# A change to a kernel

A Trainium2 kernel in raw Bass. Each change is traced through the code before it is run; then its result is given, and at the end why.

## The inputs

From the reference program:

~~~python
kernel_name = 'mk_perceiver_d1_seqx_r8_4116b9'
~~~

The reference program's inputs, by name, type and shape:

~~~text
x: float32 [4, 128, 128]
ctx_1024: float32 [4, 2048, 128]
mask_BxS2_bf1: bool [4, 2048]
L0_xattn_ln1_s: float32 [128]
L0_xattn_ln1_b: float32 [128]
L0_xattn_lnc_s: float32 [128]
L0_xattn_lnc_b: float32 [128]
L0_xattn_Wq: float32 [128, 1024]
L0_xattn_Wkv: float32 [128, 2048]
L0_xattn_null_kv: float32 [2, 64]
L0_xattn_Wo: float32 [1024, 128]
L0_xattn_lno_s: float32 [128]
L0_xattn_lno_b: float32 [128]
L0_attn_Wq: float32 [128, 128]
L0_attn_bq: float32 [128]
L0_attn_Wk: float32 [128, 128]
L0_attn_bk: float32 [128]
L0_attn_Wv: float32 [128, 128]
L0_attn_bv: float32 [128]
L0_attn_Wo: float32 [128, 128]
L0_attn_norm_w: float32 [8]
L0_ffn_ln_g: float32 [128]
L0_ffn_ln_b: float32 [128]
L0_ffn_attn_w: float32 [128, 128]
L0_ffn_attn_b: float32 [128]
L0_ffn_gate_w: float32 [128, 8]
L0_ffn_w1: float32 [8, 128, 512]
L0_ffn_b1: float32 [8, 512]
L0_ffn_w2: float32 [8, 512, 128]
L0_ffn_b2: float32 [8, 128]
L0_ffn_next_w: float32 [128, 128]
L0_ffn_next_b: float32 [128]
~~~

## The kernel

This version passes the check below. Parts that the changes do not touch are left out, as marked.

~~~python
from contextlib import ExitStack
import numpy as np
import concourse.bass as bass
from concourse import mybir
ALU = mybir.AluOpType
ACT = mybir.ActivationFunctionType
AX_X = mybir.AxisListType.X
F32 = mybir.dt.float32
F16 = mybir.dt.float16
U8 = mybir.dt.uint8
P = 128
B = 4
# ... lines 13 to 15 left out
H, DH = 16, 64
HT = H * DH // P
NHEADS = B * H
# ... lines 19 to 21 left out
QSCALE = H ** -0.5
# ... lines 23 to 35 left out
def build(nc, x, ctx_in, mask, Wq, Wkv, Wo, w1, w2, vectors, spread, squares, rope, out):
    with ExitStack() as ctx:
# ... lines 38 to 40 left out
        def S(name):
            if name not in sems:
                sems[name] = ctx.enter_context(nc.semaphore(name))
            return sems[name]
        cx = sb("cx", [P, NT, P])
        cs = sb("cs", [P, 3, 4, JT, P], F16)
        qh = sb("qh", [P, NHEADS * P], F16)
        ql = sb("ql", [P, NHEADS * P], F16)
        pw = sb("pw", [P, 4, UK])
        ph = sb("ph", [P, 2, NCTX], F16)
        pl = sb("pl", [P, 2, NCTX], F16)
        ring = sb("ring", [P, 6144])
        pT = ring[:, :].bitcast(F16).rearrange("p (s w t q) -> p s w t q", s=3, w=2, t=JT)
        absorb = sb("absorb", [P, H, P])
        wvo = sb("wvo", [P, H, P + 1])
# ... lines 56 to 58 left out
        def c_of(b, which):
            return cs[:, b % 3, which]
# ... lines 61 to 74 left out
        w_parts = [cxf[:, 2048 * k:2048 * (k + 1)].bitcast(F16) for k in range(4)]
# ... lines 76 to 86 left out
        ident16 = sb("ident16", [P, P], F16)
# ... lines 88 to 99 left out
        nullm = sb("nullm", [P, H])
# ... lines 101 to 125 left out
        pnull = sb("pnull", [P, NHEADS])
        rms = sb("rms", [P, 2 * DH])
        ps = ctx.enter_context(nc.psum_tensor("ps", [P, 8, 512], F32))
        psf = ps[:, :, :].rearrange("p a n -> p (a n)")
        REGION = [psf[:, 1024 * r:1024 * (r + 1)] for r in range(3)]
        PAIR4 = psf[:, 2048:3072]
        PAIR6 = psf[:, 3072:4096]
        SC = REGION[0:2]
        absf = absorb[:, :, :].rearrange("p h d -> p (h d)")
        qhf, qlf = qh[:, :].bitcast(F32), ql[:, :].bitcast(F32)
        def four(flat):
            return flat.rearrange("p (b n) -> p b n", b=B)
        yh, x1, u, x1u = (four(absf[:, 512 * k:512 * (k + 1)]) for k in range(4))
        uT, qk, cross = qhf[:, 0:512], qhf[:, 512:1536], qhf[:, 1536:2048]
        qk_r, qk_sq, val = qlf[:, 0:1024], qlf[:, 1024:1536], qlf[:, 1536:2048]
        vz = slot2[:, 0:2048]
        st_flat = slot2[:, 2048:4096]
        st = st_flat.bitcast(F16).rearrange("p (b s h c) -> p b s h c", b=B, s=2, h=H2)
        patt = [stage[:, k] for k in range(4)] + [pw[:, k, :] for k in range(2)]
        PATT = (0, 1, 2, 3, 4, 5, 0, 1)
        hb = pw[:, 0:2].rearrange("p a n -> p (a n)")
        hg = pw[:, 2:4].rearrange("p a n -> p (a n)")
        zT = phf[:, 0:512]
        w3, wh, x2 = (four(phf[:, 512 * k:512 * (k + 1)]) for k in range(1, 4))
        wnT, xaT, yT = plf[:, 0:512], plf[:, 512:1024], plf[:, 1536:2048]
        xah, xal = plf[:, 1024:1280].bitcast(F16), plf[:, 1280:1536].bitcast(F16)
        hgh, hgl = ring[:, 2048:3072].bitcast(F16), ring[:, 3072:4096].bitcast(F16)
        fo, fg, fin = (four(ring[:, 512 * k:512 * (k + 1)]) for k in range(3))
        rsy = sb("rsy", [P, 2])
        def stT(b):
            flat = (qhf, qlf)[b // 2][:, 2048 + 512 * (b % 2):2560 + 512 * (b % 2)]
            return flat.bitcast(F16).rearrange("p (s g n) -> p s g n", s=2, g=4)
        ST_BANK = (0, 1, 4, 2)
        S2 = (1, 2, 0, 1, 0, 1, 0, 1)
        Z_BANK = 5
        def scores2_of(hb_):
            return psf[:, 1024 * S2[hb_]:1024 * S2[hb_] + 1024]
        def by_parity(banks):
            return banks.rearrange("p (o j n) -> p o j n", o=2, n=P)
        def of_head(flat, h):
            return flat.rearrange("p (b h n) -> p h b n", b=B, h=H)[:, h]
        def o_bank(h):
            return 6 + h % 2
        def spare_bank(i):
# ... lines 170 to 176 stand in the diff
        ROOTS = {1: (5, 7), 2: (18, 19), 3: (34, 35)}
        CASTS = {1: (9, 11), 2: (23, 27), 3: (39, 43)}
        NORMED = {1: (2, 4), 2: (7, 10), 3: (13, 16)}
        def raw_of(k):
            return cxf[:, 1024 * (k % 2):1024 * (k % 2) + 1024] if k < 4 else stage[:, k % 4]
        def split_of(k):
            at, flat = 2048 * (k % 2), w_parts[(k // 2 + 1) % 4]
            return flat[:, at:at + 1024], flat[:, at + 1024:at + 2048]
        def expert_tile(k0, e, t):
            at = (e % 2 * FT + t) * P
            return [part[:, at:at + P] for part in split_of(k0 + e // 2)]
        block = ctx.enter_context(nc.Block())
        T, V, A, G = nc.tensor, nc.vector, nc.scalar, nc.gpsimd
        def batches(g):
            return range(*GROUPS[g])
        def columns(g, w):
            return slice(GROUPS[g][0] * w, GROUPS[g][1] * w)
        @block.sync
        def _(sp):
            sp.dma_start(vrow, vectors).then_inc(S("vec_in"), 16)
            sp.dma_start(wq[:, 512:1024], Wq[:, 512:1024]).then_inc(S("wq_in"), 16)
            first = ctx_in[0].rearrange("(p t) d -> p t d", p=P)
            sp.dma_start(cx[:, 0:JT // 2, :], first[:, 0:JT // 2, :]).then_inc(S("ctx_in0a"), 16)
            sp.dma_start(cx[:, JT // 2:JT, :], first[:, JT // 2:JT, :]).then_inc(S("ctx_in0b"), 16)
            sp.dma_start(mask8[:, :, :], mask.rearrange("b (p t) -> p b t", p=P)).then_inc(S("mask_in"), 16)
            sp.dma_start(aw_in, squares[M_AW:M_NEXT].rearrange("k p n -> p k n")).then_inc(S("aw_in"), 16)
            sp.dma_start(rowb[:, :], spread.partition_broadcast(P)).then_inc(S("row_in"), 16)
            for b in range(1, B):
                sp.dma_start(cx[:, b * JT:(b + 1) * JT, :],
                             ctx_in[b].rearrange("(p t) d -> p t d", p=P)).then_inc(S(f"ctx_in{b}"), 16)
            sp.dma_start(late_w[:, :, :], squares[M_NEXT:M_ATTN + 1].rearrange("k p n -> p k n")).then_inc(S("late_in"), 16)
            sp.dma_start(rp[:, :], rope).then_inc(S("late_in"), 16)
            def turn_hi(i):
                sp.wait_ge(S("ph_ready"), 2 * i + 2)
                if i >= 3:
                    sp.wait_ge(S("o_mm"), i - 2)
                sp.dma_start_transpose(pT[:, i % 3, 0], ph[:, i % 2, :]).then_inc(S(f"phT{i % 2}"), 16)
# ... lines 214 to 219 stand in the diff
                    sp.wait_ge(S("c0_lo"), 1)
                    sp.wait_ge(S("c0_lo1"), 2)
                elif k < 4:
                    sp.wait_ge(S("w_lo"), 2 * (k - 1))
                else:
                    sp.wait_ge(S("o_mm"), 2 * H)
                dst = raw_of(k)[:, 512 * half:512 * half + 512]
                if k < 4:
                    sp.dma_start(dst, w1[n]).then_inc(S(f"w_in{k % 4}"), 16)
                else:
                    sp.dma_start(dst.rearrange("p (t n) -> p t n", t=FT),
                                 w2[n - E].rearrange("(t p) n -> p t n", p=P)).then_inc(S(f"w_in{k % 4}"), 16)
# ... lines 232 to 237 stand in the diff
            o4 = out.rearrange("(m o) t d -> t o m d", o=2)
            for half in range(2):
                sp.wait_ge(S("fin"), half + 1)
                sp.dma_start(o4[:, half], fin[:, half::2]).then_inc(S("stored"), 16)
            sp.wait_ge(S("stored"), 32)
        @block.gpsimd
        def _(gp):
            n = [0]
            def step(ins):
                n[0] += 1
                ins.then_inc(S("gp_step"), 1)
                gp.wait_ge(S("gp_step"), n[0])
            step(G.memset(ident[:, :], 0.0))
            step(G.affine_select(out=ident[:, :], in_=ident[:, :], compare_op=ALU.not_equal, fill=1.0,
                                 base=0, pattern=[[-1, P]], channel_multiplier=1))
            step(G.tensor_copy(dmat[:, :], ident[:, :]))
            G.memset(dmat[0:1, 1:P], -1.0).then_inc(S("consts"), 1)
            step(G.memset(causal[:, :], 1.0))
            G.affine_select(out=causal[:, :], in_=causal[:, :], compare_op=ALU.is_ge, fill=0.0,
                            base=0, pattern=[[1, P]], channel_multiplier=-1).then_inc(S("causal"), 1)
            step(G.memset(wvo[:, :, P:P + 1], 0.0))
            step(G.memset(wvo[0:1, :, P:P + 1], 1.0))
            step(G.memset(mhalf[:, :], -0.5))
            G.tensor_copy(ident16[:, :], ident[:, :]).then_inc(S("ident16"), 1)
            gp.wait_ge(S("ctx_in0b"), 16)
            gp.wait_ge(S("c_scale"), 1)
            for t in range(14, JT):
                last = G.tensor_scalar(cx[:, t, :], cx[:, t, :], mv[:, t, 0:1], rmask[:, t:t + 1],
                                       op0=ALU.subtract, op1=ALU.mult)
            last.then_inc(S("c0_norm_gp"), 1)
            for k in range(2):
                gp.wait_ge(S("c0_hi1"), k + 1)
                tiles = slice(8 + 4 * k, 12 + 4 * k)
                G.tensor_tensor(c_of(0, 1)[:, tiles, 1:P], cx[:, tiles, 1:P], c_of(0, 0)[:, tiles, 1:P],
                                ALU.subtract).then_inc(S("c0_lo1"), 1)
            gp.wait_ge(S("wo_in"), 16)
            step(G.tensor_tensor(wo_sum[:, :, :], wo[:, 0:4, :], wo[:, 4:8, :], ALU.add))
            step(G.tensor_tensor(wo_sum[:, 0:2, :], wo_sum[:, 0:2, :], wo_sum[:, 2:4, :], ALU.add))
            G.tensor_tensor(wo_sum[:, 0, :], wo_sum[:, 0, :], wo_sum[:, 1, :], ALU.add).then_inc(S("wo_summed"), 1)
            def low_parts(i):
                if i >= 2:
                    gp.wait_ge(S(f"plT{i % 2}"), 16 * (i // 2))
                for half in range(2):
# ... lines 281 to 285 left out
            def ln_root(b, half):
                part = ln_col[:, b, 0, 8 * half:8 * half + 8]
                gp.wait_ge(S("ln_var"), 2 * (b - 1) + half + 1)
                G.tensor_tensor(part, part, mhalf[:, 0:8], ALU.pow).then_inc(S("ln_root"), 1)
# ... lines 290 to 310 left out
            def weight_lo_gp(n_):
# ... lines 312 to 314 left out
                part = slice(512 * half, 512 * half + 512)
                G.tensor_tensor(lo[:, part], raw_of(k)[:, part], hi[:, part], ALU.subtract).then_inc(S("w_lo_gp"), 1)
# ... lines 317 to 322 left out
            for i in range(NHEADS):
                low_parts(i)
                for b, when in ROOTS.items():
                    if i in when:
                        ln_root(b, when.index(i))
                if i in LOW_WEIGHTS_GP:
                    weight_lo_gp(LOW_WEIGHTS_GP.index(i))
# ... lines 330 to 339 left out
                if i in (52, 55):
                    gp.wait_ge(S("o_mm"), 3 * H)
                    half = (52, 55).index(i)
# ... lines 343 to 355 left out
        def _(act):
            act.dma_start(x_sb[:, :, :], x.rearrange("b t d -> t b d")).then_inc(S("x_in"), 16)
            act.dma_start(wq[:, 0:512], Wq[:, 0:512]).then_inc(S("wq_in"), 16)
            act.dma_start(wkv[:, 0:H * DH], Wkv[:, 0:H * DH]).then_inc(S("wk_in"), 16)
            act.dma_start(wkv[:, H * DH:], Wkv[:, H * DH:]).then_inc(S("wv_in"), 16)
# ... lines 361 to 379 left out
            def norm_first(t0, t1):
                for t in range(t0, t1):
                    last = A.activation(cx[:, t, :], cx[:, t, :], ACT.Identity, bias=nmr[:, t:t + 1], scale=rmask[:, t:t + 1])
                last.then_inc(S("c0_normed"), 1)
            def cast_first(count, t0, t1):
                act.wait_ge(S("c0_normed"), count)
                A.activation(c_of(0, 0)[:, t0:t1, 1:P], cx[:, t0:t1, 1:P], ACT.Copy).then_inc(S("c0_hi1"), 1)
# ... lines 387 to 401 left out
            A.activation(c_of(0, 2)[:, JT // 2:, :].rearrange("p t d -> p (t d)"), ps[:, 0, :].bitcast(F16),
# ... lines 403 to 408 left out
            query_hi(1, 4, 1)
            def value_output(k, banks):
                act.wait_ge(S("wvo_mm"), k + 1)
                A.activation(wvo[:, k * 8:(k + 1) * 8, 0:P].rearrange("p (j o) n -> p o j n", o=2),
                             by_parity(banks), ACT.Copy).then_inc(S("wvo_ready"), 1)
            def exps(i):
                act.wait_ge(S("m_ready"), i + 1)
                for half in range(2):
                    unit = 2 * i + half
                    if unit >= 4:
                        act.wait_ge(S("pl_ready"), unit - 3)
                    A.activation(pw[:, unit % 4, :], region(unit), ACT.Exp,
                                 bias=negm[:, i:i + 1]).then_inc(S("p32_ready"), 1)
                if i < 3:
                    query_hi(2 * i + 2, 5, i + 2)
                for half in range(2):
                    unit = 2 * i + half
                    act.wait_ge(S("p32_ready"), unit + 1)
                    if i >= 2 and half == 0:
                        act.wait_ge(S(f"phT{i % 2}"), 16 * (i // 2))
                    A.activation(ph[:, i % 2, half * UK:(half + 1) * UK], pw[:, unit % 4, :], ACT.Copy).then_inc(S("ph_ready"), 1)
            def null_exps(g):
                act.wait_ge(S("null_arg"), 4 * g + 4)
                A.activation(pnull[:, 4 * g:4 * g + 4], pnull[:, 4 * g:4 * g + 4], ACT.Exp).then_inc(S("pnull"), 1)
            def norm_tiles(b, t0, t1):
                if t0 in (0, 8):
                    act.wait_ge(S("ln_cols"), 2 * (b - 1) + t0 // 8 + 1)
                for t in range(t0, t1):
                    at = b * JT + t
                    last = A.activation(cx[:, at, :], cx[:, at, :], ACT.Identity, bias=ln_col[:, b, 1, t:t + 1],
                                        scale=ln_col[:, b, 0, t:t + 1])
                last.then_inc(S("c_normed"), 1)
            def hi_tiles(b, half):
                act.wait_ge(S("c_normed"), NORMED[b][half])
                t0 = 8 * half
                tiles = slice(b * JT + t0, b * JT + t0 + 8)
                if b == 1:
                    act.wait_ge(S("c0_mm"), 1)
                elif b == 3:
                    act.wait_ge(S("o_mm"), H)
                A.activation(c_of(b, 0)[:, t0:t0 + 8, 1:P], cx[:, tiles, 1:P], ACT.Copy).then_inc(S("c_cast"), 1)
                A.activation(c_of(b, 0)[:, t0:t0 + 8, 0:1], mless[:, tiles].unsqueeze(2), ACT.Copy).then_inc(S("c_cast"), 1)
            def den_column(b):
# ... lines 452 to 458 stand in the diff
                A.activation(raw_of(k), raw_of(k), ACT.Copy, scale=WSCALE).then_inc(S("w_scaled"), 1)
            def weight_hi(k):
                act.wait_ge(S(f"w_in{k % 4}"), 32 * (k // 4 + 1))
                if k < 6:
                    act.wait_ge(S("c_sub"), 4 * (k // 2 + 1))
                else:
                    act.wait_ge(S("w_lo"), 4)
                    act.wait_ge(S("w_lo_gp"), 4)
                if k >= 2:
                    act.wait_ge(S("w_scaled"), k - 1)
                A.activation(split_of(k)[0], raw_of(k), ACT.Copy, scale=1.0 if k >= 2 else WSCALE).then_inc(S("w_hi"), 1)
            def squares_of(g):
                act.wait_ge(S("qkv_ready"), g + 1)
                if g:
                    act.wait_ge(S("rms_var"), g)
                q = qk[:, columns(g, 2 * P)]
                A.activation(qk_sq[:, 0:q.shape[1]], q, ACT.Square).then_inc(S("qk_squared"), 1)
            def root_rms(g):
                act.wait_ge(S("rms_var"), g + 1)
                v = rms[:, columns(g, 2 * H2)]
                A.activation(v, v, ACT.Sqrt, bias=eps[:, 2:3], scale=1.0 / D2).then_inc(S("rms_sd"), 1)
            def one_over_rms(g):
                act.wait_ge(S("rms_var"), g + 1)
                v = rms[:, columns(g, 2 * H2)]
                A.activation(v, v, ACT.Ln, bias=eps[:, 2:3], scale=1.0 / D2).then_inc(S("rms_ln"), 1)
                act.wait_ge(S("rms_ln"), 1)
                A.activation(v, v, ACT.Exp, scale=-0.5).then_inc(S("rms_sd"), 1)
            def second_copies(g):
                act.wait_ge(S("st_hi"), g + 1)
                b2 = columns(g, 1)
                A.activation(st[:, b2, 0, :, 2 * D2:3 * D2], st[:, b2, 0, :, 0:D2], ACT.Copy).then_inc(S("st_copy"), 1)
                A.activation(st[:, b2, 1, :, D2:2 * D2], st[:, b2, 1, :, 0:D2], ACT.Copy).then_inc(S("st_copy"), 1)
            def values(g):
                act.wait_ge(S("val_ready"), g + 1)
                act.wait_ge(S("vz_clear"), 2)
                b2 = columns(g, 1)
                vz5 = vz.rearrange("p (b g x) -> p b g x", b=B, g=4)
                v5 = val.rearrange("p (b g j d) -> p b g j d", b=B, g=4, d=D2)
                for k in range(4):
                    A.activation(vz5[:, b2, :, k * (32 + D2):k * (32 + D2) + D2],
                                 v5[:, b2, :, k, :], ACT.Copy).then_inc(S("vz_ready"), 1)
            def square_pattern(hb_):
                act.wait_ge(S("s2_mm"), hb_ + 1)
# ... lines 502 to 507 left out
            for i in range(NHEADS):
# ... lines 509 to 515 left out
                if i in (0, 14, 30, 46):
                    den_column((0, 14, 30, 46).index(i))
# ... lines 518 to 520 left out
                for b, when in CASTS.items():
                    if i in when:
                        hi_tiles(b, when.index(i))
                if i in (29, 33, 45, 47, 49, 53):
                    weight_scale(2 + (29, 33, 45, 47, 49, 53).index(i))
                elif i in (14, 16, 31, 34, 46, 48, 51, 55):
                    weight_hi((14, 16, 31, 34, 46, 48, 51, 55).index(i))
# ... lines 528 to 548 left out
            A.activation(stT(2).rearrange("p s g n -> p (s g n)"), ps[:, ST_BANK[2], :].bitcast(F16),
# ... lines 550 to 575 left out
        def _(dve):
# ... lines 577 to 625 left out
            step(V.memset(c_of(0, 1)[:, :, 0:1], 0.0))
# ... lines 627 to 647 left out
            step(V.tensor_copy(c_of(0, 0)[:, :, 0:1], mless[:, 0:JT].unsqueeze(2)))
# ... lines 649 to 657 left out
            def turned_first(part, half, bank):
                V.tensor_copy(c_of(0, 2 + part)[:, 8 * half:8 * half + 8, :].rearrange("p t d -> p (t d)"),
                              ps[:, bank, :].bitcast(F16)).then_inc(S("turn0_dve"), 1)
# ... lines 661 to 668 left out
                V.scalar_tensor_tensor(out=of_head(ql[:, :], h), in0=four(ps[:, bank, :]), scalar=qbias[:, 0:1],
                                       in1=of_head(qh[:, :], h), op0=ALU.add, op1=ALU.subtract).then_inc(S("ql_ready"), 1)
            for t in range(JT // 2):
                step(V.tensor_scalar(cx[:, t, :], cx[:, t, :], mv[:, t, 0:1], rmask[:, t:t + 1], op0=ALU.subtract, op1=ALU.mult))
            settle()
            step(V.tensor_copy(c_of(0, 0)[:, first8, 1:P], cx[:, first8, 1:P]))
            settle()
            dve.sem_inc(S("c0_hi0"), 1)
            V.tensor_tensor(c_of(0, 1)[:, first8, 1:P], cx[:, first8, 1:P], c_of(0, 0)[:, first8, 1:P],
                            ALU.subtract).then_inc(S("c0_lo"), 1)
            dve.wait_ge(S("turn0_mm"), 1)
            turned_first(0, 0, 1)
            query_lo(0, 2, 0)
            dve.wait_ge(S("turn0_mm"), 3)
            turned_first(1, 0, 3)
            dve.wait_ge(S("null_mm"), 1)
            done(V.tensor_scalar(nneg[:, :], ps[:, 1, 0:NHEADS], -1.0, None, op0=ALU.mult), "nulls")
            dve.wait_ge(S("turn0_mm"), 4)
            turned_first(1, 1, 2)
            def ln_stats(b, t0, t1):
                if t0 == 0:
                    dve.wait_ge(S(f"ctx_in{b}"), 16)
                for t in range(t0, t1):
                    step(V.bn_stats(stats_b[:, t, :], cx[:, b * JT + t, :]))
            def ln_moments(b, half):
                settle()
                tiles = slice(8 * half, 8 * half + 8)
                for t in range(8 * half, 8 * half + 8):
                    step(V.bn_aggr(mv_b[:, b, t, :], stats_b[:, t, :]))
                settle()
                V.tensor_scalar(ln_col[:, b, 0, tiles], mv_b[:, b, tiles, 1], 1e-6, None, op0=ALU.add).then_inc(S("ln_var"), 1)
            def ln_columns(b, half):
                tiles = slice(8 * half, 8 * half + 8)
                scale, shift = ln_col[:, b, 0, tiles], ln_col[:, b, 1, tiles]
                dve.wait_ge(S("ln_root"), 2 * (b - 1) + half + 1)
                step(V.tensor_tensor(scale, scale, mcol[:, b * JT + 8 * half:b * JT + 8 * half + 8], ALU.mult))
                settle()
                V.scalar_tensor_tensor(out=shift, in0=mv_b[:, b, tiles, 0], scalar=-1.0, in1=scale, op0=ALU.mult,
                                       op1=ALU.mult).then_inc(S("ln_cols"), 1)
            def lo_tiles(b, part):
                t0 = 4 * part
                dve.wait_ge(S("c_cast"), 4 * (b - 1) + 2 * (part // 2) + 2)
                if part == 0 and b < 3:
# ... lines 712 to 722 stand in the diff
                part = slice(512 * half, 512 * half + 512)
                V.scalar_tensor_tensor(out=lo[:, part], in0=raw_of(k)[:, part], scalar=WSCALE, in1=hi[:, part],
                                       op0=ALU.mult, op1=ALU.subtract).then_inc(S("w_lo"), 1)
            def head_max(i):
                for half in range(2):
                    unit = 2 * i + half
                    dve.wait_ge(S("s_mm"), unit + 1)
                    V.tensor_reduce(mx[:, i % 2, half:half + 1], region(unit), op=ALU.max, axis=AX_X,
                                    negate=True).then_inc(S("dve_step"), 1)
                    n[0] += 1
                settle()
                V.tensor_scalar(negm[:, i:i + 1], mx[:, i % 2, 0:1], mx[:, i % 2, 1:2], nneg[:, i:i + 1],
                                op0=ALU.min, op1=ALU.min).then_inc(S("m_ready"), 1)
            def null_args(g):
                dve.wait_ge(S("m_ready"), 4 * g + 4)
                for h in range(4 * g, 4 * g + 4):
                    V.tensor_scalar(pnull[:, h:h + 1], negm[:, h:h + 1], nneg[:, h:h + 1], None,
                                    op0=ALU.subtract).then_inc(S("null_arg"), 1)
            def sum_out(h):
                dve.wait_ge(S("o_mm"), h + 1)
                if h >= 2:
                    dve.wait_ge(S("zh_mm"), h - 1)
                V.tensor_copy(osb[:, h % 2, :], ps[:, o_bank(h), 0:P]).then_inc(S("o_out"), 1)
            def add_head(h):
                b, zh = h // H, ps[:, o_bank(h), P:2 * P + 1]
                dve.wait_ge(S("pnull"), h // 4 + 1)
                dve.wait_ge(S("zh_mm"), h + 1)
                step(V.tensor_scalar(den[:, h:h + 1], zh[:, P:P + 1], pnull[:, h:h + 1], None, op0=ALU.add))
                settle()
                step(V.reciprocal(rden[:, h:h + 1], den[:, h:h + 1]))
                settle()
                if h:
                    dve.wait_ge(S("y_acc"), h)
                else:
                    dve.wait_ge(S("c0_ready"), 1)
                V.scalar_tensor_tensor(out=y3[:, b, :], in0=zh[:, 0:P], scalar=rden[:, h:h + 1],
                                       in1=y3[:, b, :] if h % H else c0[:, :], op0=ALU.mult,
                                       op1=ALU.add).then_inc(S("y_acc"), 1)
            def out_moments(g):
                dve.wait_ge(S("y_acc"), GROUPS[g][1] * H)
                moments(y3, "y", batches(g))
            def out_scaled(t):
                step(V.scalar_tensor_tensor(out=yh[:, t, :], in0=y3[:, t, :], scalar=mv2[:, t, 0:1], in1=lnos,
# ... lines 766 to 805 left out
            def values_out(g, part):
                k = len(batches(g))
                dve.wait_ge(S("val_mm"), g + 1)
                V.tensor_tensor(val[:, columns(g, P)].rearrange("p (b n) -> p b n", b=k),
                                part.rearrange("p (b n) -> p b n", b=k),
# ... lines 811 to 849 left out
            def parts_out(b):
                dve.wait_ge(S("stT_mm"), b + 1)
                V.tensor_copy(stT(b).rearrange("p s g n -> p (s g n)"),
                              ps[:, ST_BANK[b], :].bitcast(F16)).then_inc(S(f"stT{b}"), 1)
# ... lines 854 to 861 left out
            def between(i):
# ... lines 863 to 883 left out
                    dve.wait_ge(S("y_rs"), 1)
                    residual(0)
                elif i == 46:
                    residual_moments(0)
                elif i == 48:
                    dve.wait_ge(S("x1_rs"), 1)
                    normalise(u, x1, rs2, "u_ready", batches(0))
                elif i == 49:
                    keep_sum(0)
                elif i == 51:
                    out_moments(1)
                elif i == 52:
                    out_scaled(2)
                elif i == 53:
                    rope_cos(0)
                elif i == 54:
                    dve.wait_ge(S("y_rs"), 2)
                    residual(1)
                    residual_moments(1)
                elif i == 55:
                    rope_squares(0)
                elif i == 56:
                    rope_cross(0)
                    dve.wait_ge(S("x1_rs"), 2)
                    normalise(u, x1, rs2, "u_ready", batches(1))
                elif i == 57:
                    keep_sum(1)
                elif i == 58:
                    rope_sum(0)
                elif i == 59:
                    rope_high(0)
                elif i == 60:
                    rope_low(0, 0)
                elif i == 61:
                    rope_cos(1)
                    rope_low(0, 1)
                elif i == 63:
                    rope_squares(1)
                    rope_cross(1)
                if i in LOW_WEIGHTS:
                    weight_lo(LOW_WEIGHTS.index(i) // 2, LOW_WEIGHTS.index(i) % 2)
            for i in range(NHEADS):
                if i == 4:
                    dve.wait_ge(S("awT_mm"), 1)
# ... lines 928 to 935 stand in the diff
                    projected(0, spare_bank(i))
                elif i == 53:
                    values_out(0, ps[:, spare_bank(i), 0:2 * P])
                elif i == 58:
                    tokens_out(1, spare_bank(i))
                elif i == 60:
                    values_out(1, ps[:, spare_bank(i), 2 * P:3 * P])
                    projected(1, spare_bank(i))
                head_max(i)
                if i >= 4:
                    add_head(i - 4)
                if i % 4 == 3:
                    null_args(i // 4)
                if i == 0:
                    query_lo(1, 4, 1)
                    dve.wait_ge(S("wvT_mm"), 1)
                    step(V.tensor_copy(wvT.rearrange("p t d -> p (t d)"), PAIR6))
                    settle()
                    V.tensor_scalar(wvT[:, :, 0:1], wvT[:, :, 0:1], V_col(col, V_NV), None,
                                    op0=ALU.subtract).then_inc(S("wvT_ready"), 1)
                    query_lo(2, 5, 2)
                elif i in (1, 2):
                    query_both(2 * i + 1, 4)
                    query_lo(2 * i + 2, 5, i + 2)
                elif i in (3, 4):
                    query_both(i + 4, 4)
                between(i)
                if i >= 3:
                    sum_out(i - 3)
                if i == 3:
                    dve.wait_ge(S("c0_mm"), 1)
                    V.tensor_copy(c0[:, :], ps[:, 5, 0:P]).then_inc(S("c0_ready"), 1)
            parts_out(0)
            parts_out(1)
            add_head(60)
            sum_out(61)
            rope_sum(1)
            add_head(61)
            rope_high(1)
            rope_low(1, 0)
            rope_low(1, 1)
            sum_out(62)
            add_head(62)
            sum_out(63)
# ... lines 980 to 1011 left out
            def attn_low(part, bank):
                V.scalar_tensor_tensor(out=xal[:, part], in0=ps[:, bank[0], bank[1]], scalar=V_col(col, V_AB), in1=xah[:, part],
# ... lines 1014 to 1074 left out
        def _(pe):
            def mm(o, a, b_, start=True, stop=True, **k):
                return T.matmul(o, a, b_, start=start, stop=stop, **k)
            pe.wait_ge(S("consts"), 1)
            pe.wait_ge(S("vec_in"), 16)
            T.transpose(ps[:, 6, 0:NVEC], vrow, ident[0:NVEC, 0:NVEC]).then_inc(S("vec_mm"), 1)
            def keep_busy(count, bank=3):
                for _ in range(count):
                    mm(ps[:, bank, 0:P], ident16[:, :], ident16[:, :])
            pe.wait_ge(S("ident16"), 1)
            keep_busy(16)
            pe.wait_ge(S("wq_in"), 32)
            for t in range(HT):
                last = T.transpose(PAIR4[:, t * P:(t + 1) * P], wq[:, t * P:(t + 1) * P], ident[:, :])
            last.then_inc(S("wqT_mm"), 1)
            for b in range(B):
                pe.wait_ge(S("xn_ready"), b + 1)
                last = T.transpose(ps[:, 6, b * P:(b + 1) * P], xn[:, b, :], ident[:, :])
# ... lines 1093 to 1102 left out
            for odd in range(2):
                r = slice(odd * DH, (odd + 1) * DH)
                for h in range(odd, H, 2):
                    last = mm(by_parity(psf[:, 2048:4096])[:, odd, h // 2, :], wqT[r, h // 2, :], wkT[r, h // 2, :])
                last.then_inc(S("absorb_mm"), 1)
            def query(h, bank):
                mm(ps[:, bank, :], absorb[:, h, :], xnT[:, :]).then_inc(S("g_mm"), 1)
            def turn_first(part, half, bank):
                for t in range(8):
                    last = T.transpose(ps[:, bank, :].bitcast(F16)[:, t * P:(t + 1) * P],
                                       c_of(0, part)[:, 8 * half + t, :], ident16[:, :])
                last.then_inc(S("turn0_mm"), 1)
            def value_transposed():
                pe.wait_ge(S("wv_in"), 16)
                pe.wait_ge(S("absorb_rest"), 2)
                for t in range(HT):
                    last = mm(PAIR6[:, t * P:(t + 1) * P], wkv[:, (HT + t) * P:(HT + t + 1) * P], lmat[:, :])
                last.then_inc(S("wvT_mm"), 1)
            def value_output(k, banks):
                if k == 0:
                    pe.wait_ge(S("wvT_ready"), 1)
                    pe.wait_ge(S("wo_in"), 16)
                else:
                    pe.wait_ge(S("wvo_ready"), k)
                for odd in range(2):
                    r = slice(odd * DH, (odd + 1) * DH)
                    for h in range(odd, 8, 2):
                        t = (k * 8 + h) // 2
                        last = mm(by_parity(banks)[:, odd, h // 2, :], wvT[r, t, :], wo[r, t, :])
                last.then_inc(S("wvo_mm"), 1)
            pe.wait_ge(S("absorb0"), 1)
            query(0, 2)
            pe.wait_ge(S("c0_hi0"), 1)
            turn_first(0, 0, 1)
            pe.wait_ge(S("c0_hi1"), 2)
            turn_first(0, 1, 0)
            pe.wait_ge(S("c0_lo"), 1)
            turn_first(1, 0, 3)
            pe.wait_ge(S("nullm"), 2)
            pe.wait_ge(S("turn0_dve"), 1)
            for b in range(B):
                last = mm(ps[:, 1, b * H:(b + 1) * H], xnT[:, b * P:(b + 1) * P], nullm[:, :])
            last.then_inc(S("null_mm"), 1)
            pe.wait_ge(S("c0_lo1"), 2)
            pe.wait_ge(S("ql_ready"), 1)
# ... lines 1148 to 1164 stand in the diff
                if i == 0:
# ... lines 1166 to 1172 stand in the diff
                    unit = 2 * i + half
                    if unit == 1:
                        pe.wait_ge(S("turn0_dve"), 3)
                    elif 2 <= unit < 10:
                        pe.wait_ge(S("p32_ready"), unit - 1)
                    elif unit == 10:
                        pe.wait_ge(S("c0_ready"), 1)
                        pe.wait_ge(S("ql_ready"), 9)
                    elif unit > 10:
                        pe.wait_ge(S("p32_ready"), unit - 2)
                    for kk, (a, cT) in enumerate(((qh, hT), (ql, hT), (qh, lT))):
                        for c in range(2):
                            keys = half * UK + c * 512
                            last = mm(region(unit)[:, c * 512:(c + 1) * 512], a[:, q], cT[:, keys:keys + 512],
                                      start=kk == 0, stop=kk == 2)
                    last.then_inc(S("s_mm"), 1)
            def average_hi(h):
                b, s = h // H, h % 3
                out_ = ps[:, o_bank(h), 0:P]
                if h % H == 0:
                    pe.wait_ge(S("c_den"), b + 1)
                if h >= 2:
                    pe.wait_ge(S("y_acc"), h - 1)
                pe.wait_ge(S(f"phT{h % 2}"), 16 * (h // 2 + 1))
                for t in range(JT):
                    mm(out_, c_of(b, 0)[:, t, :], pT[:, s, 0, t, :], start=t == 0, stop=False)
                    mm(out_, c_of(b, 1)[:, t, :], pT[:, s, 0, t, :], start=False, stop=False)
            def average_lo(h):
                b, s = h // H, h % 3
                pe.wait_ge(S(f"plT{h % 2}"), 16 * (h // 2 + 1))
                for t in range(JT):
                    last = mm(ps[:, o_bank(h), 0:P], c_of(b, 0)[:, t, :], pT[:, s, 1, t, :], start=False, stop=t == JT - 1)
                last.then_inc(S("o_mm"), 1)
            def to_output(h):
                pe.wait_ge(S("o_out"), h + 1)
                mm(ps[:, o_bank(h), P:2 * P + 1], osb[:, h % 2, :], wvo[:, h % H, :]).then_inc(S("zh_mm"), 1)
            def tokens_T(g, bank):
                for k, b in enumerate(batches(g)):
                    pe.wait_ge(S("u_ready"), b + 1)
                    last = T.transpose(ps[:, bank, k * P:(k + 1) * P], u[:, b, :], ident[:, :])
                last.then_inc(S("uT_mm"), 1)
            def project(g, bank):
                pe.wait_ge(S("uT_ready"), g + 1)
                for k, b in enumerate(batches(g)):
                    last = mm(ps[:, bank, k * 2 * P:(k + 1) * 2 * P], uT[:, b * P:(b + 1) * P], awT[:, 0:2 * P])
                last.then_inc(S("qkv_mm"), 1)
            def project_values(g, part):
                for k, b in enumerate(batches(g)):
                    last = mm(part[:, k * P:(k + 1) * P], uT[:, b * P:(b + 1) * P], awT[:, 2 * P:3 * P])
                last.then_inc(S("val_mm"), 1)
            for i in range(NHEADS):
                if i == 4:
                    pe.wait_ge(S("aw_in"), 16)
                    for k in range(4):
                        last = T.transpose(ps[:, 7, k * P:(k + 1) * P], aw_in[:, k, :], ident[:, :])
                    last.then_inc(S("awT_mm"), 1)
# ... lines 1229 to 1237 stand in the diff
                        tokens_T(0, spare_bank(i))
                    elif i == 52:
                        project(0, spare_bank(i))
                    elif i == 53:
                        project_values(0, ps[:, spare_bank(i), 0:2 * P])
                    elif i == 58:
                        tokens_T(1, spare_bank(i))
                    else:
                        project(1, spare_bank(i))
                        project_values(1, ps[:, spare_bank(i), 2 * P:3 * P])
                scores(i)
                if i >= 4:
                    to_output(i - 4)
                if i == 0:
                    pe.wait_ge(S("absorb_rest"), 2)
                    query(1, 4)
                    query(2, 5)
                    value_transposed()
                elif i in (1, 2):
                    pe.wait_ge(S("ql_ready"), 2 * i)
                    query(2 * i + 1, 4)
                    pe.wait_ge(S("ql_ready"), 2 * i + 1)
                    query(2 * i + 2, 5)
                    value_output(i - 1, PAIR6)
                else:
                    if i == 3:
                        pe.wait_ge(S("ql_ready"), 6)
                        query(7, 4)
                        pe.wait_ge(S("wvo_ready"), 2)
                    elif i == 4:
                        pe.wait_ge(S("ql_ready"), 8)
                        query(8, 4)
# ... lines 1270 to 1277 stand in the diff
                        pe.wait_ge(S("qkv_ready"), 1)
                    elif i == 53:
                        pe.wait_ge(S("val_ready"), 1)
                    elif i == 58:
                        pe.wait_ge(S("uT_ready"), 2)
                    elif i == 60:
                        pe.wait_ge(S("qkv_ready"), 2)
                    average_hi(i - 3)
                    average_lo(i - 3)
                    if i == 3:
                        pe.wait_ge(S("ql_ready"), 7)
                        pe.wait_ge(S("nvb"), 1)
                        pe.wait_ge(S("wo_summed"), 1)
                        mm(ps[:, 5, 0:P], nvb[:, :], wo_sum[:, 0, :]).then_inc(S("c0_mm"), 1)
            def parts_T(b):
                for s_ in range(2):
                    for q4 in range(4):
                        at = (s_ * 4 + q4) * P
                        last = T.transpose(ps[:, ST_BANK[b], :].bitcast(F16)[:, at:at + P],
                                           st[:, b, s_, 4 * q4:4 * q4 + 4, :].rearrange("p h c -> p (h c)"), ident16[:, :])
                last.then_inc(S("stT_mm"), 1)
            def scores2(hb_):
                b = hb_ // 2
                if hb_ % 2 == 0:
                    pe.wait_ge(S(f"stT{b}"), 1)
                if hb_ >= 3:
                    pe.wait_ge(S("squared"), (1, 3, 4, 5, 6)[hb_ - 3])
                for q4 in range(4):
                    for jl in range(2):
                        j = hb_ % 2 * 2 + jl
                        r = slice(32 * j, 32 * j + 32)
                        last = mm(ps[:, 2 * S2[hb_] + jl, q4 * P:(q4 + 1) * P], stT(b)[r, 1, q4, :], stT(b)[r, 0, q4, :],
                                  tile_position=(32 * j, 0))
                last.then_inc(S("s2_mm"), 1)
            def weighted(hb_):
                b, half = hb_ // 2, hb_ % 2
                pe.wait_ge(S("cut_gp"), hb_ + 1)
                if half == 0:
                    pe.wait_ge(S("vz_ready"), (4, 4, 8, 12)[b])
                for jl in range(2):
                    for q4 in range(4):
                        j = 2 * half + jl
                        vcol = b * 512 + (q4 * 4 + j) * 32
# ... lines 1321 to 1328 left out
            def wide_T(tiles, bank, at):
                for k, b in enumerate(tiles):
                    pe.wait_ge(S("wh_ready"), b + 1)
                    last = T.transpose(ps[:, bank, at + k * P:at + (k + 1) * P], wh[:, b, :], ident[:, :])
# ... lines 1333 to 1371 left out
            pe.wait_ge(S("ident16"), 1)
# ... lines 1373 to 1399 left out
            pe.wait_ge(S("y_acc"), NHEADS)
# ... lines 1401 to 1474 left out
~~~

## The check

Each version is built for the chip and then run in the instruction-level simulator with its race detector on. The run must end, and the outputs must be finite and agree with the reference within bounds. A version can fail by a data race, a semaphore race, a deadlock, NaN or inf, wrong values, a read of memory that it has not written, or a refusal by the build. The simulator fills memory that was never written with NaN and refuses most reads of bytes that still belong to an earlier tile. The race detector takes semaphore waits and drains, with what follows from them, as order. Queue order serves between TensorE's matmuls and transposes, except in the row-tile case below; on another engine it does not order a compute instruction's write after an earlier compute instruction's read, whatever the distance. It also counts as data races, when nothing orders them, two engines on one PSUM bank and 32-partition quadrant, reads included; two matmuls from different row tiles of one tiling mode into one bank and quadrant; and two Pool instructions in which different Q7 cores both read or both write the same 16 partitions, the cores being counted from each operand's start partition. A wait on an engine's compute instruction covers its earlier compute instructions. Most reads of SBUF or PSUM bytes last written under another tensor's name are refused, padding included.

## Change 1, to the kernel above

~~~diff
--- before.py
+++ after.py
@@ -170,7 +170,7 @@
             return 6 + (i + 1) % 2
         def region(unit):
             return REGION[unit % 2 if unit < 8 else (unit + 1) % 3]
-        TURNS = (12, 13, 14, 15, 25, 27, 29, 31, 41, 43, 45, 47)
+        TURNS = {12: (1, 0), 13: (1, 1), 28: (2, 0), 29: (2, 1), 44: (3, 0), 45: (3, 1)}
         NORMS = {1: {7: (0, 4), 8: (4, 8), 9: (8, 12), 10: (12, 16)},
                  2: {20: (0, 3), 21: (3, 6), 22: (6, 8), 24: (8, 11), 25: (11, 14), 26: (14, 16)},
                  3: {36: (0, 3), 37: (3, 6), 38: (6, 8), 40: (8, 11), 41: (11, 14), 42: (14, 16)}}
@@ -214,6 +214,11 @@
             def turn_lo(i):
                 sp.wait_ge(S("pl_ready"), 2 * i + 2)
                 sp.dma_start_transpose(pT[:, i % 3, 1], pl[:, i % 2, :]).then_inc(S(f"plT{i % 2}"), 16)
+            def turn_context(b, part):
+                sp.wait_ge(S(("c_cast", "c_sub")[part]), 4 * b)
+                if part == 0 and b == 3:
+                    sp.wait_ge(S("o_mm"), H)
+                sp.dma_start_transpose(c_of(b, 2 + part), c_of(b, part).rearrange("p t d -> p (t d)")).then_inc(S("turned"), 16)
             def load_weights(n):
                 k, half = n // 2, n % 2
                 if k < 2:
@@ -232,6 +237,8 @@
             LOADS = (1, 3, 5, 7, 24, 26, 28, 30, 37, 39, 41, 43, 45, 47, 49, 51)
             for i in range(NHEADS):
                 turn_hi(i)
+                if i in TURNS:
+                    turn_context(*TURNS[i])
                 turn_lo(i)
                 if i in LOADS:
                     load_weights(LOADS.index(i))
@@ -452,7 +459,7 @@
                 if b == 0:
                     act.wait_ge(S("turn0_mm"), 2)
                 else:
-                    act.wait_ge(S("turn_mm"), 4 * b - 1)
+                    act.wait_ge(S("turned"), 16 * (2 * b - 1))
                 A.activation(c_of(b, 0)[:, :, 0:1], mcol[:, b * JT:(b + 1) * JT].unsqueeze(2), ACT.Copy).then_inc(S("c_den"), 1)
             def weight_scale(k):
                 act.wait_ge(S(f"w_in{k % 4}"), 32 * (k // 4 + 1))
@@ -712,11 +719,6 @@
                     step(V.memset(c_of(b, 1)[:, :, 0:1], 0.0))
                 V.tensor_tensor(c_of(b, 1)[:, t0:t0 + 4, 1:P], cx[:, b * JT + t0:b * JT + t0 + 4, 1:P],
                                 c_of(b, 0)[:, t0:t0 + 4, 1:P], ALU.subtract).then_inc(S("c_sub"), 1)
-            def turned_out(n, bank):
-                b, part, t0 = 1 + n // 4, 2 + n % 2, n // 2 % 2 * 8
-                dve.wait_ge(S("turn_mm"), n + 1)
-                V.tensor_copy(c_of(b, part)[:, t0:t0 + 8, :].rearrange("p t d -> p (t d)"),
-                              ps[:, bank, :].bitcast(F16)).then_inc(S("turned"), 1)
             def weight_lo(k, half):
                 dve.wait_ge(S("w_hi"), k + 1)
                 hi, lo = split_of(k)
@@ -928,8 +930,6 @@
                     V.tensor_copy(awT[:, :], ps[:, 7, :]).then_inc(S("awT_ready"), 1)
                 elif 5 <= i < 12:
                     query_both(i + 4, spare_bank(i))
-                elif i in TURNS:
-                    turned_out(TURNS.index(i), spare_bank(i))
                 elif i == 50:
                     tokens_out(0, spare_bank(i))
                 elif i == 52:
@@ -1148,17 +1148,6 @@
             turn_first(1, 1, 2)
             pe.wait_ge(S("nulls"), 1)
             pe.wait_ge(S("absorb1"), 1)
-            def turn_tiles(n, bank):
-                b, part, half = 1 + n // 4, n % 2, n // 2 % 2
-                t0 = 8 * half
-                if part == 0:
-                    pe.wait_ge(S("c_cast"), 4 * (b - 1) + 2 * half + 2)
-                else:
-                    pe.wait_ge(S("c_sub"), 4 * (b - 1) + 2 * half + 2)
-                for t in range(8):
-                    last = T.transpose(ps[:, bank, :].bitcast(F16)[:, t * P:(t + 1) * P],
-                                       c_of(b, part)[:, t0 + t, :], ident16[:, :])
-                last.then_inc(S("turn_mm"), 1)
             def scores(i):
                 b = i // H
                 pe.wait_ge(S("ql_ready"), i + 1 if i < H else H)
@@ -1166,7 +1155,7 @@
                     pe.wait_ge(S("turn0_act"), 1)
                     pe.wait_ge(S("turn0_dve"), 2)
                 elif i % H == 0:
-                    pe.wait_ge(S("turned"), 4 * b)
+                    pe.wait_ge(S("turned"), 32 * b)
                 q = slice(i * P, (i + 1) * P)
                 hT, lT = (c_of(b, 2 + k).rearrange("p t d -> p (t d)") for k in range(2))
                 for half in range(2):
@@ -1229,9 +1218,6 @@
                 elif 5 <= i < 12:
                     pe.wait_ge(S("y_acc"), i - 4)
                     query(i + 4, spare_bank(i))
-                elif i in TURNS:
-                    pe.wait_ge(S("y_acc"), i - 4)
-                    turn_tiles(TURNS.index(i), spare_bank(i))
                 elif i in (50, 52, 53, 58, 60):
                     pe.wait_ge(S("y_acc"), i - 4)
                     if i == 50:
@@ -1270,8 +1256,6 @@
                         pe.wait_ge(S("awT_ready"), 1)
                     elif i < 12:
                         pe.wait_ge(S("ql_ready"), i + 5)
-                    elif i in TURNS:
-                        pe.wait_ge(S("turned"), TURNS.index(i) + 1)
                     elif i == 50:
                         pe.wait_ge(S("uT_ready"), 1)
                     elif i == 52:
~~~

### Trace

1. The diff, in order.
- `TURNS` becomes a dict: trips 12, 13, 28, 29, 44, 45 map to (batch, part).
- SP gains `turn_context(b, part)`: it waits on `c_cast` or `c_sub`, then transposes `c_of(b, part)` into `c_of(b, 2 + part)` with `turned` += 16.
- The SP loop calls it between `turn_hi(i)` and `turn_lo(i)`.
- ACT's `den_column(b)` waits `turned` >= 16*(2b-1) instead of `turn_mm` >= 4b-1.
- DVE's `turned_out` and its call go.
- PE's `turn_tiles`, its calls, the `y_acc` waits beside them and the later `turned` waits go.
- PE's `scores` at i = 16, 32, 48 waits `turned` >= 32b instead of 4b.

2. Is the new operand legal? The source is an F16 SBUF tile of 128 partitions by JT*P columns, and the destination is [P, JT, P] F16 in SBUF. The existing `dma_start_transpose(pT[:, i % 3, 0], ph[:, i % 2, :])` has the same form: a 2048-column row becomes 16 blocks of 128. The Trainium skill's page on DMA (X-bar transpose) asks for HWDGE, a 2-byte dtype, an SBUF destination and a partition count that is a multiple of 16. All hold. Block t of the destination is tile t transposed, which is what PE's transposes and the DVE copy produced. The layout closes.

3. Are the sources complete? Part 0 waits `c_cast` >= 4b. `hi_tiles` gives two increments for each half, so four per batch: values 4, 8, 12. Part 1 waits `c_sub` >= 4b, with one increment per four-tile part, four per batch. Column 0 of part 1 comes from the memset ahead of the subtraction for b < 3, and for b = 3 from the memset of `c_of(0, 1)` in slot 0. A wait on an engine's compute instruction covers its earlier compute instructions. The sources close.

4. Are the destinations free? Batches 1 and 2 use slots 1 and 2, whose parts 2 and 3 have no earlier printed user under the name `c_of`. Batch 3 uses slot 0, whose parts 2 and 3 were read by scores 0 to 15. SP reaches trip 44 after `ph_ready` >= 90, which follows ACT's exponentials of head 44, hence `m_ready` 45, `s_mm`, and PE's earlier scores. The overwrite is ordered. ACT's `hi_tiles(3)` waits `o_mm` >= 16 before rewriting part 0, and `lo_tiles(3)` follows it through `c_cast`.

5. Can SP's new waits block the pipeline? At trip 12 `c_cast` >= 4 needs `hi_tiles(1, 1)`, called on ACT's trip 11. At trip 13 `c_sub` >= 4 needs DVE's subtractions. The calls of `lo_tiles` are left out. The old PE code needed all four before `scores(15)`, so DVE had to issue them before `head_max(15)`. DVE's trip 14 needs `o_mm` 12 for `sum_out(11)`, that is transposes of head 11, issued earlier on SP. No circle appears there. Trips 28/29 and 44/45 come after casts at 27 and 43. The old code needed the last `c_sub` at trips 31 and 47, so the same argument bounds it: DVE's trip 30 needs `sum_out(27)`, whose turns precede SP's trip 29. PE's `scores(16)` needs `turned` 32, both issued by SP trip 13. The head-13 transposes that PE wants on its trip 16 come after that. No deadlock on the printed lines.

6. Removed waits: `y_acc` >= i-4 protected the spare bank used by `turn_tiles`; that bank use is gone on both PE and DVE. `average_hi` keeps its own `y_acc` >= h-1. The remaining spare-bank users at 5 to 11 and 50 to 60 keep their waits. This closes.

7. Transposes on two streams corrupt each other, per the Trainium skill. The printed transposes are all issued from SP, one stream. ACT's printed DMAs are plain loads. This closes.

8. Does `turned` >= 16 on ACT identify the DMA of (1, 0)? The increments are SP trip 12: (1, 0), +16; trip 13: (1, 1), +16. Between them SP runs `turn_lo(12)`, with `pl_ready` >= 26, then `turn_hi(13)` with `ph_ready` >= 28 and `o_mm` >= 11, then `c_sub` >= 4. None waits on `turned`. `ph_ready` 28 comes from ACT's `exps(13)`, before `den_column(1)` of ACT's trip 14. `c_sub` 4 depends on casts and DVE only. So nothing requires (1, 0) to have landed when (1, 1) is issued.

9. Is a DMA's +16 one event, or is queue order enough? The Trainium skill's DMA page says each of up to 16 engines posts its own +1, that completion is not FIFO per issuing engine, and that two DMAs in flight on one semaphore can let a wait pass early. With (1, 0) at 10 and (1, 1) at 6 the count is 16 while (1, 0) is still reading `c_of(1, 0)`. ACT then writes column 0 of the same tile with `mcol`. The wait can be met by different increments.

10. The same for b = 2: at ACT's trip 30 the wait is 48, after 32 from batch 1, with (2, 0) and (2, 1) issued at SP trips 28 and 29. For b = 3 the wait is 80, with trips 44 and 45. PE's waits 32, 64, 96 ask for the full total of what has been issued, and any next pair is issued only after that wait has passed, through `s_mm` and `ph_ready`, so those are sound.

11. Comparison with the shared semaphores already present: `wq_in` is awaited at 32, its total; `stored` at 32, its total. `phT{i % 2}` and `plT{i % 2}` alternate, and ACT's `exps(i)` waits for the previous one of its parity before the `ph_ready` that lets the next be issued. The partial-sum wait on `turned` has no such gate.

12. Weighing: layout, sources, destinations and deadlock close. The wait `16 * (2 * b - 1)` in `den_column` does not, since its second contributor can be in flight. The column-0 write against the DMA read is a consequence of the same ambiguity. The forecast is a semaphore race on `turned`, first for b = 1.

Verdict before the run: it fails with a semaphore race (chance of passing: 14 in 100).

### Result

The version failed with a semaphore race.

~~~text
SemaphoreRace: Activation (I-1116) waits for semaphore $123 turned >= 16, which can be met by SP (I-137) (incremented it to 16) and also by SP (I-144) (incremented it to 32): on hardware the wait may pass after either.
~~~

## Trying a fix

Steps 8 to 10 found it: ACT's `den_column(1)` waits `turned` >= 16, which SP's I-137, likely (1, 0), or I-144, likely (1, 1), can meet. A repair can use a count for each part, so that ACT's wait names part 0 alone.

~~~diff
--- before.py
+++ after.py
@@ -219,5 +219,5 @@
                 if part == 0 and b == 3:
                     sp.wait_ge(S("o_mm"), H)
-                sp.dma_start_transpose(c_of(b, 2 + part), c_of(b, part).rearrange("p t d -> p (t d)")).then_inc(S("turned"), 16)
+                sp.dma_start_transpose(c_of(b, 2 + part), c_of(b, part).rearrange("p t d -> p (t d)")).then_inc(S(("turned", "turned_lo")[part]), 16)
             def load_weights(n):
                 k, half = n // 2, n % 2
@@ -460,5 +460,5 @@
                     act.wait_ge(S("turn0_mm"), 2)
                 else:
-                    act.wait_ge(S("turned"), 16 * (2 * b - 1))
+                    act.wait_ge(S("turned"), 16 * b)
                 A.activation(c_of(b, 0)[:, :, 0:1], mcol[:, b * JT:(b + 1) * JT].unsqueeze(2), ACT.Copy).then_inc(S("c_den"), 1)
             def weight_scale(k):
@@ -1156,5 +1156,6 @@
                     pe.wait_ge(S("turn0_dve"), 2)
                 elif i % H == 0:
-                    pe.wait_ge(S("turned"), 32 * b)
+                    pe.wait_ge(S("turned"), 16 * b)
+                    pe.wait_ge(S("turned_lo"), 16 * b)
                 q = slice(i * P, (i + 1) * P)
                 hT, lT = (c_of(b, 2 + k).rearrange("p t d -> p (t d)") for k in range(2))
~~~

Each semaphore now gains 16 per batch. The next increment follows `ph_ready` 58 or 90, which comes after ACT's wait at trip 14 or 30 and, through `s_mm`, after PE's waits at `scores(16)` or `scores(32)`. No engine waits for a later transpose than before, so no new deadlock appears. One semaphore is added while `turn_mm` is gone. The remaining risk is a left-out user of `turned` or of the transposed slots, hidden by the first fault. Chance of passing: 85 in 100.

The patched version passed the check.

The run confirms that separate counts for the two parts remove the race and that no other fault was hidden, though the patched version was not run on a chip. The patch cures the fault: ACT waits for part 0 alone and PE for both. It gives up no overlap and no part of the change, and the cost is one more semaphore. Another place to mend, not tried, is SP itself: it could wait for the part 0 transpose before it issues part 1.

## Why change 1 failed

A wait for less than the total issued names no DMA, unless the DMAs that it leaves out are issued only after that wait has passed or after the DMAs that it counts have completed. The message shows it, and the Trainium skill's DMA page gives the reason. A chip could be harmed: ACT may write `mcol` into column 0 of `c_of(1, 0)` while the transpose still reads `mless` there (not run). Before the change ACT waited on `turn_mm`, raised by PE's transposes, which complete in order.

The trace in hindsight. The forecast before the first run was right, by the true cause. Steps 8 and 9 decided it. The counts 28, 11, 26, 48, 80 and 32/64/96 recount correctly.

Step 5 has one false statement: "The head-13 transposes that PE wants on its trip 16 come after that." SP runs `turn_hi(13)` before `turn_context(1, 1)`, so only the low transpose comes after. Its finding of no deadlock stands.

Step 11 credits ACT's `exps(i)` with gating both; for `plT` the gate is Pool's `low_parts`. Step 5 leans on left-out `lo_tiles` calls, and step 8 on the left-out call of `exps`. The order that the fix gives, `ph_ready` 58 or 90 after ACT's wait, rests on that left-out call too. The patched version settles the doubts on transpose layout, slot reuse and deadlock in the simulator only.

To carry over. When engine-raised counts are replaced by DMA completions on one semaphore, check each wait for less than the total issued: the next DMA on that semaphore must be issued only after that wait has passed or after the DMAs that it counts have completed, or the DMAs need separate semaphores.
